# A change to a kernel

A Trainium2 kernel in Tile for eight cores. Each change is traced through the code before it is run; then its result is given, and at the end why.

## The inputs

From the reference program:

~~~python
kernel_name = 'mk_decoder_preln_d1_seqx_r8_ab15ef'
~~~

The reference program's inputs, by name, type and shape, before any split over the cores:

~~~text
x: bfloat16 [64, 64, 256]
ctx_512: bfloat16 [64, 64, 64]
L0_attn_Wq: bfloat16 [16, 256, 16]
L0_attn_bq: bfloat16 [16, 16]
L0_attn_Wk: bfloat16 [4, 256, 16]
L0_attn_bk: bfloat16 [4, 16]
L0_attn_Wv: bfloat16 [4, 256, 16]
L0_attn_bv: bfloat16 [4, 16]
L0_xattn_Wc: bfloat16 [256, 256]
L0_xattn_bc: bfloat16 [256]
L0_ffn_gate_weight: bfloat16 [64, 256]
L0_ffn_Wg: bfloat16 [64, 176, 256]
L0_ffn_Wu: bfloat16 [64, 176, 256]
L0_ffn_Wd: bfloat16 [64, 256, 176]
L0_ffn_Sg: bfloat16 [352, 256]
L0_ffn_Su: bfloat16 [352, 256]
L0_ffn_Sd: bfloat16 [256, 352]
~~~

## The kernel

This version passes the check below.

~~~python
import numpy as np
import ml_dtypes
import concourse.tile as tile
from concourse import bass, mybir
from concourse.libnrt import ArmIdentity, get_fabric
BF = mybir.dt.bfloat16
F32 = mybir.dt.float32
F16 = mybir.dt.float16
I32 = mybir.dt.int32
ALU = mybir.AluOpType
AF = mybir.ActivationFunctionType
AX = mybir.AxisListType
GROUPS = [list(range(8))]
NT = 4
WLOW = 150
SKEW = 12
NEG = -1.0e30
def input_shard_spec():
    c = ("core_a", "core_b", "hbm")
    return {
        "L0_ffn_Wg": (c, None, None),
        "L0_ffn_Wu": (c, None, None),
        "L0_ffn_Wd": (c, None, None),
    }
def enc(u):
    return np.where(u < 2048, u - 2048, u - 2047)
class Blob:
    def __init__(self):
        self.parts = []
        self.at = {}
        self.n = 0
    def add(self, name, arr):
        a = np.zeros((128, arr.shape[1]), np.float32)
        a[: arr.shape[0]] = arr
        self.parts.append(a)
        self.at[name] = (self.n, arr.shape[0], arr.shape[1])
        self.n += arr.shape[1]
    def array(self):
        return np.concatenate(self.parts, axis=1)
def make_blobs():
    p = np.arange(128)
    f0, b0, f1, h1 = Blob(), Blob(), Blob(), Blob()
    f0.add("ident_f", np.eye(128))
    gm = np.zeros((128, 4))
    gm[p, (p % 64) // 16] = 0.25
    f0.add("gmask", gm)
    vm = np.zeros((128, 2))
    vm[p, p // 64] = 1.0
    f0.add("vmask", vm)
    b0.add("idup", (p[:, None] % 64 == p[None, :] % 64).astype(np.float32))
    q = np.arange(64)
    mq = np.where(q[None, :] > q[:, None], NEG, 0.0)
    b0.add("maskq", np.tile(mq, (2, 1)))
    mk = np.where(q[:, None] > q[None, :], NEG, 0.0)
    b0.add("maskk", np.tile(mk, (2, 1)))
    sel = np.zeros((128, 2, 2, 128))
    for half in range(2):
        for m in range(2):
            for pp in range(2):
                for g2 in range(2):
                    sel[64 * half + m * 4 + 2 * pp + g2, m, pp, 64 * g2:64 * g2 + 64] = -1.0
    b0.add("sel", sel.reshape(128, 512))
    r32 = np.arange(32)
    j, e = r32 // 8, r32 % 8
    f1.add("lt", ((e[:, None] == e[None, :]) & (j[:, None] < j[None, :])).astype(np.float32))
    f1.add("ta", (e[:, None] == e[None, :]).astype(np.float32))
    f1.add("e8", (e[:, None] == np.arange(8)[None, :]).astype(np.float32))
    kk = np.arange(96)
    kch, ke = kk // 8, kk % 8
    f1.add("md", (ke[:, None] == np.arange(8)[None, :]).astype(np.float32))
    ma = np.zeros((96, 6))
    ma[kk, ke // 2] = 1.0
    ma[kk, 4 + ke // 4] = 1.0
    f1.add("ma", ma)
    f1.add("d8", np.tile(np.eye(8).reshape(1, 64), (128, 1)))
    sa = np.zeros((96, 2, 8, 128))
    for cl in range(8):
        c = kch * 8 + cl
        for i in range(96):
            if c[i] < 64:
                sa[i, 0, cl, 64 * (ke[i] % 2) + c[i]] = 1.0
            else:
                sa[i, 1, cl, 32 * (ke[i] % 4) + c[i] - 64] = 1.0
    h1.add("sa", sa.reshape(96, 2048))
    for h in range(2):
        ue = np.zeros((128, 8, 4, 4))
        for qq in range(4):
            for jj in range(4):
                n = 512 * (4 * h + jj) + 64 * (2 * qq + p // 64) + p % 64
                ue[:, :, qq, jj] = enc(n)[:, None]
        h1.add("uenc%d" % h, ue.reshape(128, 128))
    return f0, b0, f1, h1
def make_core_tables():
    p = np.arange(128)
    tid = np.zeros((8, 128, 4), np.float32)
    for r in range(8):
        for t in range(4):
            tid[r, :, t] = 512 * (2 * t + p // 64) + 64 * r + p % 64
    it = np.zeros((2, 8, 2, 128), np.float32)
    for h in range(2):
        for r in range(8):
            for t in range(2):
                it[h, r, t] = enc(512 * (4 * h + 2 * t + p // 64) + 64 * r + p % 64)
    return tid, it.reshape(2, 2048).astype(np.float16)
def kernel(tc: tile.TileContext, ins: dict, outs: list) -> None:
    nc = tc.nc
    out = outs[0]
    V, S, P, T, Y = nc.vector, nc.scalar, nc.gpsimd, nc.tensor, nc.sync
    pid = nc.sync.partition_id()
    from contextlib import ExitStack
    with ExitStack() as es:
        cp = es.enter_context(tc.tile_pool(name="cp", bufs=1))
        wk = es.enter_context(tc.tile_pool(name="wk", bufs=4))
        lt = es.enter_context(tc.tile_pool(name="lt", bufs=1))
        dr = es.enter_context(tc.tile_pool(name="dr", bufs=1, space=bass.MemoryType.DRAM))
        psA = es.enter_context(tc.tile_pool(name="psA", bufs=2, space=bass.MemoryType.PSUM))
        psB = es.enter_context(tc.tile_pool(name="psB", bufs=2, space=bass.MemoryType.PSUM))
        psC = es.enter_context(tc.tile_pool(name="psC", bufs=2, space=bass.MemoryType.PSUM))
        rw = es.enter_context(tc.tile_pool(name="rw", bufs=1))
        rx_cm = tc.tile_pool(name="rx", bufs=1)
        rx = rx_cm.__enter__()
        def pb(shape, dt=F32):
            return psB.tile(shape, dt, tag="b", name="pb")
        def pc(shape, dt=F32):
            return psC.tile(shape, dt, tag="c", name="pc")
        def pa(shape, dt=F32):
            return psA.tile(shape, dt, tag="a", name="pa")
        cs = {}
        def blob(name, b, dt, eng):
            npdt = {BF: ml_dtypes.bfloat16, F16: np.float16, F32: np.float32}[dt]
            t = cp.tile([128, b.n], dt, name="c_" + name)
            d = nc.inline_tensor(b.array().astype(npdt), name="k_" + name)
            eng.dma_start(out=t[:], in_=d[:])
            for k, (o, rows, n) in b.at.items():
                cs[k] = t[0:rows, o:o + n]
        f0, b0, f1, h1 = make_blobs()
        wq_b = cp.tile([128, 16, 2, 16], BF, name="wq_b")
        wk_b = cp.tile([128, 4, 2, 16], BF, name="wk_b")
        wv_b = cp.tile([128, 4, 2, 16], BF, name="wv_b")
        xt = cp.tile([128, NT, 256], BF, name="xt")
        cx = rw.tile([128, NT, 2, 64], BF, name="cx")
        cv = rw.tile([128, 8, 64], BF, name="cv")
        xv = ins["x"][:].rearrange("(t c r) s e -> c r s t e", r=8, c=2)
        cxv = ins["ctx_512"][:].rearrange("(t c r) s e -> c r s t e", r=8, c=2)
        cvv = ins["ctx_512"][:].rearrange("(b r) s e -> r s b e", r=8)
        blob("f0", f0, F32, S)
        Y.dma_start(out=xt[0:64, :, :], in_=xv[0, bass.ds(pid, 1)].rearrange("r s t e -> s (r t) e"))
        S.dma_start(out=wk_b[:], in_=ins["L0_attn_Wk"][:].rearrange("h (p k) d -> p h (k d)", k=2))
        Y.dma_start(out=xt[64:128, :, :], in_=xv[1, bass.ds(pid, 1)].rearrange("r s t e -> s (r t) e"))
        S.dma_start(out=wv_b[:], in_=ins["L0_attn_Wv"][:].rearrange("h (p k) d -> p h (k d)", k=2))
        S.dma_start(out=wq_b[:], in_=ins["L0_attn_Wq"][:].rearrange("h (p k) d -> p h (k d)", k=2))
        warm = cp.tile([128, 1], F32, name="warm")
        V.memset(warm[:], 0.0)
        S.activation(warm[:], warm[:], AF.Exp)
        bqk = cp.tile([128, 3], BF, name="bqk")
        bqv = ins["L0_attn_bq"][:].rearrange("(g m i) (d o) -> m i g d o", m=2, i=2, o=1)
        for m in range(2):
            for i in range(2):
                P.dma_start(out=bqk[64 * i:64 * i + 64, m:m + 1], in_=bqv[m, i])
        bkv = ins["L0_attn_bk"][:].rearrange("h (d o) -> (h d) o", o=1)
        for i in range(2):
            P.dma_start(out=bqk[64 * i:64 * i + 64, 2:3], in_=bkv)
        bvr = cp.tile([128, 64], BF, name="bvr")
        Y.dma_start(out=bvr[:], in_=ins["L0_attn_bv"][:].rearrange("(o h) d -> o (h d)", o=1).to_broadcast([128, 64]))
        blob("b0", b0, BF, Y)
        for c in range(2):
            Y.dma_start(out=cx[64 * c:64 * c + 64, :, 0, :], in_=cxv[c, bass.ds(pid, 1)].rearrange("r s t e -> s (r t) e"))
        for h in range(2):
            Y.dma_start(out=cv[64 * h:64 * h + 64, :, :], in_=cvv[bass.ds(pid, 1)].rearrange("r s b e -> s (r b) e"))
        wc_b = rw.tile([128, 2, 256], BF, name="wc_b")
        Y.dma_start(out=wc_b[:], in_=ins["L0_xattn_Wc"][:].rearrange("(a p) i -> p a i", p=128))
        bcr = cp.tile([1, 256], BF, name="bcr")
        Y.dma_start(out=bcr[:], in_=ins["L0_xattn_bc"][:].rearrange("(o h) -> o h", o=1))
        gt_b = cp.tile([64, 256], BF, name="gt_b")
        Y.dma_start(out=gt_b[:], in_=ins["L0_ffn_gate_weight"][:])
        sg_b = rw.tile([88, 2, 4, 256], BF, name="sg_b")
        Y.dma_start(out=sg_b[:, 0], in_=ins["L0_ffn_Sg"][:].rearrange("(a p) i -> p a i", p=88))
        Y.dma_start(out=sg_b[:, 1], in_=ins["L0_ffn_Su"][:].rearrange("(a p) i -> p a i", p=88))
        sd_b = rw.tile([128, 2, 352], BF, name="sd_b")
        Y.dma_start(out=sd_b[:], in_=ins["L0_ffn_Sd"][:].rearrange("(a p) i -> p a i", p=128))
        tidt, itt = make_core_tables()
        tid_d = nc.inline_tensor(tidt, name="k_tid")
        it_d = nc.inline_tensor(itt, name="k_it")
        wg_b = rx.tile([88, 2, 16, 256], BF, name="wg_b")
        wd_b = rx.tile([128, 16, 176], BF, name="wd_b")
        Y.dma_start(out=wg_b[:, 0], in_=ins["L0_ffn_Wg"][:].rearrange("e (a p) i -> p (e a) i", p=88))
        Y.dma_start(out=wg_b[:, 1], in_=ins["L0_ffn_Wu"][:].rearrange("e (a p) i -> p (e a) i", p=88))
        Y.dma_start(out=wd_b[:], in_=ins["L0_ffn_Wd"][:].rearrange("e (a p) i -> p (e a) i", p=128))
        blob("f1", f1, F32, Y)
        blob("h1", h1, F16, Y)
        tid = cp.tile([128, 4], F32, name="tid")
        Y.dma_start(out=tid[:], in_=tid_d[bass.ds(pid, 1), :, :].rearrange("r p t -> (r p) t"))
        it = cp.tile([128, 2048], F16, name="it")
        Y.dma_start(out=it[:], in_=it_d[0:1, :].to_broadcast([128, 2048]))
        idf = cs["ident_f"]
        idb = cp.tile([128, 128], BF, name="idb")
        idh = cp.tile([128, 128], F16, name="idh")
        ones = cp.tile([128, 128], BF, name="ones")
        mhalf = cp.tile([128, 1], F32, name="mhalf")
        V.memset(mhalf[:], -0.5)
        bias = cp.tile([128, 256], BF, name="bias")
        wq = cp.tile([128, 2, 256], BF, name="wq")
        wkv = cp.tile([128, 2, 192], BF, name="wkv")
        bqf = cp.tile([128, 2], F32, name="bqf")
        bkg = cp.tile([128, 4], F32, name="bkg")
        xb = cp.tile([128, NT, 256], F32, name="xb")
        mts = []
        for i in range(4):
            m_ = cp.tile([128, 128], F32, name=f"mt{i}")
            V.memset(m_[:], 0.0)
            mts.append(m_)
        V.memset(ones[:], 1.0)
        V.memset(bias[:], 0.0)
        for k in range(2):
            for dup in range(2):
                V.tensor_copy(wkv[:, k, 64 * dup:64 * dup + 64].rearrange("e (h d) -> e h d", d=16), wk_b[:, :, k, :])
            V.tensor_copy(wkv[:, k, 128:192].rearrange("e (h d) -> e h d", d=16), wv_b[:, :, k, :])
        V.tensor_copy(idb[:], idf)
        V.tensor_copy(idh[:], idf)
        for k in range(2):
            V.tensor_copy(wq[:, k, :].rearrange("e (i g d) -> e i g d", i=4, g=4), wq_b[:].rearrange("e (g i) k d -> e i k g d", i=4)[:, :, k])
        V.tensor_copy(bqf[:], bqk[:, 0:2])
        V.tensor_scalar(out=bkg[:], in0=cs["gmask"], scalar1=bqk[:, 2:3], scalar2=None, op0=ALU.mult)
        vb1 = cp.tile([128, 8, 2, 2, 17], F16, name="vb1")
        vb2 = cp.tile([128, 8, 2, 2, 17], F16, name="vb2")
        for vb in (vb1, vb2):
            P.tensor_copy(vb[:, :, :, :, 16], cs["vmask"].unsqueeze(1).unsqueeze(1).to_broadcast([128, 8, 2, 2]))
        kb2 = cp.tile([128, 8, 4, 64], F16, name="kb2")
        wcT = cp.tile([128, 2, 256], BF, name="wcT")
        gtT = cp.tile([128, 2, 64], F32, name="gtT")
        sgT = cp.tile([128, 2, 2, 352], BF, name="sgT")
        sdT = cp.tile([88, 4, 256], BF, name="sdT")
        def mask_k(dst, src, bk):
            for g in range(4):
                if bk:
                    S.activation(dst[:, :, g, :], src, AF.Identity, scale=cs["gmask"][:, g:g + 1], bias=bkg[:, g:g + 1])
                else:
                    S.activation(dst[:, :, g, :], src, AF.Copy, scale=cs["gmask"][:, g:g + 1])
        def setup_x():
            V.tensor_copy(bias[0:1, :], bcr[:])
        def add_bv(t):
            P.tensor_tensor(out=xb[:, t].rearrange("p (g i d) -> p g i d", g=4, i=4), in0=xt[:, t].rearrange("p (g i d) -> p g i d", g=4, i=4),
                            in1=bvr[:].rearrange("p (g d) -> p g d", g=4).unsqueeze(2).to_broadcast([128, 4, 4, 16]), op=ALU.add)
        def setup_cross():
            for t in range(NT):
                P.tensor_copy(cx[:, t, 1, :], cx[:, t, 0, :])
            for t in range(NT):
                pt = pb([128, 128], BF)
                T.transpose(pt[:], cx[:, t].rearrange("p a d -> p (a d)"), idb[:])
                mask_k(kb2[:, 2 * t:2 * t + 2], pt[:].rearrange("p (c k) -> p c k", c=2), False)
            for b in range(8):
                P.tensor_tensor(out=vb2[:, b, :, :, 0:16], in0=cv[:, b].rearrange("p (a g d) -> p a g d", a=2, g=2),
                                in1=cs["vmask"].unsqueeze(1).unsqueeze(3).to_broadcast([128, 2, 2, 16]), op=ALU.mult)
            for i in range(2):
                pt = pb([128, 256], BF)
                for o in range(2):
                    T.transpose(pt[:, 128 * o:128 * o + 128], wc_b[:, o, 128 * i:128 * i + 128], idb[:])
                S.copy(wcT[:, i, :], pt[:])
        def setup_router():
            pt = pb([128, 2, 64], BF)
            for i in range(2):
                T.transpose(pt[:, i, :], gt_b[:, 128 * i:128 * i + 128], idb[0:64, 0:64])
            S.copy(gtT[:], pt[:])
        def setup_shared():
            for gu in range(2):
                pt = pb([128, 2, 352], BF)
                for i in range(2):
                    for a in range(4):
                        T.transpose(pt[:, i, 88 * a:88 * a + 88], sg_b[:, gu, a, 128 * i:128 * i + 128], idb[0:88, 0:88])
                S.copy(sgT[:, gu], pt[:])
            pt = pb([88, 4, 256], BF)
            for a in range(4):
                for o in range(2):
                    T.transpose(pt[:, a, 128 * o:128 * o + 128], sd_b[:, o, 88 * a:88 * a + 88], idb[:])
            S.mul(sdT[:], pt[:], 0.5)
        mi = [0]
        def attn_core(qT, kb, vb, causal):
            sc = pa([128, 2, 2, 256])
            halves = [slice(64 * h, 64 * h + 64) for h in range(2)]
            if causal:
                for h, r in enumerate(halves):
                    T.matmul(sc[:, h].rearrange("p m (g k) -> p (m g) k", g=4), lhsT=cs["idup"][r, :], rhs=cs["maskq"][r, :].unsqueeze(1).to_broadcast([64, 8, 64]), start=True, stop=False, skip_group_check=True)
            for m in range(2):
                for h, r in enumerate(halves):
                    for c in range(2):
                        T.matmul(sc[64 * c:64 * c + 64, h, m, :], lhsT=qT[r, m, 64 * c:64 * c + 64], rhs=kb[r, c, :, :].rearrange("p g k -> p (g k)"),
                                 start=(not causal and m == 0), stop=True, skip_group_check=True)
            mt = mts[mi[0] % 4]
            mi[0] += 1
            V.tensor_reduce(out=mt[:].rearrange("p (h x) -> p h x", h=2)[:, :, 0:8],
                            in_=sc[:].rearrange("p h m (g k) -> p h (m g) k", g=4), axis=AX.X, op=ALU.max)
            yield
            mp = pb([128, 128])
            T.transpose(mp[:], mt[:], idf)
            mT = wk.tile([128, 128], BF, tag="mT", name="mT")
            S.copy(mT[:], mp[:])
            yield
            st = pa([128, 2, 2, 2, 2, 64])
            if causal:
                for h, r in enumerate(halves):
                    T.matmul(st[:, h].rearrange("p c a m q -> p (c a m) q"), lhsT=cs["idup"][r, :], rhs=cs["maskk"][r, :].unsqueeze(1).to_broadcast([64, 8, 64]), start=True, stop=False, skip_group_check=True)
            for pp in range(2):
                for m in range(2):
                    for h, r in enumerate(halves):
                        T.matmul(st[:, h, :, pp, m, :], lhsT=cs["sel"][r, (m * 2 + pp) * 128:(m * 2 + pp) * 128 + 128],
                                 rhs=mT[r, :].rearrange("p (c q) -> p c q", c=2), start=(not causal and pp == 0 and m == 0), stop=False, skip_group_check=True)
            for c in range(2):
                for pp in range(2):
                    for h, r in enumerate(halves):
                        T.matmul(st[:, h, c, pp], lhsT=kb[r, c, 2 * pp:2 * pp + 2, :].rearrange("p g k -> p (g k)"),
                                 rhs=qT[r, :, 64 * c:64 * c + 64], start=False, stop=True, skip_group_check=True)
            pT = wk.tile([128, 2, 2, 2, 2, 64], F16, tag="pT", name="pT", bufs=3)
            S.activation(pT[:], st[:], AF.Exp)
            yield
            o = pb([128, 2, 2, 2, 2, 17])
            for h in range(2):
                for pp in range(2):
                    for m in range(2):
                        for c in range(2):
                            T.matmul(o[64 * c:64 * c + 64, pp, :, m, h, :], lhsT=pT[:, h, c, pp, m, :],
                                     rhs=vb[:, c, pp].rearrange("p g d -> p (g d)"), start=True, stop=True, skip_group_check=True)
            ov = o[:].rearrange("p a g m h d -> p (a g m h) d")
            rs = wk.tile([128, 16], F32, tag="rs", name="rs")
            V.reciprocal(rs[:], ov[:, :, 16])
            on = wk.tile([128, 256], F32, tag="on", name="on", bufs=2)
            V.tensor_tensor(out=on[:].rearrange("p (h d) -> p h d", d=16), in0=ov[:, :, 0:16], in1=rs[:].unsqueeze(2).to_broadcast([128, 16, 16]), op=ALU.mult)
            return on
        def layernorm(x, out):
            st = wk.tile([128, 6], F32, tag="bst", name="bst")
            V.bn_stats(st[:], x)
            mv = wk.tile([128, 2], F32, tag="bmv", name="bmv")
            V.bn_aggr(mv[:], st[:])
            rstd = wk.tile([128, 1], F32, tag="rstd", name="rstd")
            V.tensor_scalar(out=rstd[:], in0=mv[:, 1:2], scalar1=1e-5, scalar2=None, op0=ALU.add)
            P.tensor_tensor(out=rstd[:], in0=rstd[:], in1=mhalf[:], op=ALU.pow)
            oa_, ia_ = out(x)
            V.tensor_scalar(out=oa_, in0=ia_, scalar1=mv[:, 0:1], scalar2=rstd[:], op0=ALU.subtract, op1=ALU.mult)
        def split(pt):
            hi = wk.tile([128, 2, 128], BF, tag="hi", name="hi")
            S.copy(hi[:], pt[:])
            lo = wk.tile([128, 2, 128], BF, tag="lo", name="lo")
            V.tensor_tensor(out=lo[:], in0=pt[:], in1=hi[:], op=ALU.subtract)
            return hi, lo
        x2 = cp.tile([128, NT, 256], F32, name="x2")
        acs = cp.tile([88, NT, 4, 128], BF, name="acs")
        h3b = cp.tile([128, NT, 256], BF, name="h3b")
        W = cp.tile([128, NT, 64], F32, name="W")
        WT = cp.tile([64, 8, 64], F32, name="WT")
        def attn_tile(t, first=False):
            xn = wk.tile([128, 256], F32, tag="xn", name="xn", bufs=3)
            layernorm(xt[:, t, :], lambda x: (xn[:], x))
            if first:
                setup_x()
            yield
            pt = pb([128, 2, 128])
            for k in range(2):
                T.transpose(pt[:, k, :], xn[:].rearrange("p (f k) -> p k f", k=2)[:, k, :], idf)
            xs = split(pt)
            yield
            add_bv(t)
            pq = pb([128, 512])
            for m in range(3):
                for k in range(2):
                    for x_ in range(2):
                        T.matmul(pq[:, 128 * m:128 * m + 128], lhsT=wq[:, k, 128 * m:128 * m + 128] if m < 2 else wkv[:, k, 0:128], rhs=xs[x_][:, k, :],
                                 start=(m == 0 and k == 0 and x_ == 0), stop=(k == 1 and x_ == 1), skip_group_check=True)
            for c in range(2):
                for k in range(2):
                    for x_ in range(2):
                        for d in range(2):
                            T.matmul(pq[64 * d:64 * d + 64, 384 + 64 * c:448 + 64 * c], lhsT=xs[x_][:, k, 64 * c:64 * c + 64], rhs=wkv[:, k, 128:192],
                                     start=False, stop=(k == 1 and x_ == 1), skip_group_check=True)
            qT = wk.tile([128, 2, 128], F16, tag="qT", name="qT")
            for m in range(2):
                S.activation(qT[:, m, :], pq[:, 128 * m:128 * m + 128], AF.Identity, bias=bqf[:, m:m + 1])
            kb = wk.tile([128, 2, 4, 64], F16, tag="kb", name="kb")
            mask_k(kb, pq[:, 256:384].rearrange("p (c k) -> p c k", c=2), True)
            for c in range(2):
                V.tensor_tensor(out=vb1[:, 2 * t + c, :, :, 0:16], in0=pq[:, 384 + 64 * c:448 + 64 * c].rearrange("p (a g d) -> p a g d", a=2, g=2),
                                in1=cs["vmask"].unsqueeze(1).unsqueeze(3).to_broadcast([128, 2, 2, 16]), op=ALU.mult)
            yield
            on = yield from attn_core(qT, kb, vb1[:, 2 * t:2 * t + 2], True)
            yield
            x1 = wk.tile([128, 256], F32, tag="x1", name="x1")
            P.tensor_tensor(out=x1[:], in0=on[:], in1=xb[:, t, :], op=ALU.add)
            if first:
                setup_cross()
            x2n = wk.tile([128, 256], F16, tag="x2n", name="x2n")
            layernorm(x1[:], lambda x: (x2n[:].rearrange("p (i g d) -> p g i d", i=4, g=4), x.rearrange("p (g i d) -> p g i d", i=4, g=4)))
            yield
            pt = pb([128, 2, 128], F16)
            for m in range(2):
                T.transpose(pt[:, m, :], x2n[:, 128 * m:128 * m + 128], idh[:])
            qT = wk.tile([128, 2, 128], F16, tag="qT", name="qT")
            S.copy(qT[:], pt[:])
            yield
            on = yield from attn_core(qT, kb2[:, 2 * t:2 * t + 2], vb2[:, 2 * t:2 * t + 2], False)
            yield
            pt = pb([128, 2, 128])
            for k in range(2):
                T.transpose(pt[:, k, :], on[:, 128 * k:128 * k + 128], idf)
            os = split(pt)
            yield
            px = pb([128, 256])
            T.matmul(px[:], lhsT=ones[:], rhs=bias[:], start=True, stop=False)
            for k in range(2):
                for x_ in range(2):
                    T.matmul(px[:], lhsT=os[x_][:, k, :], rhs=wcT[:, k, :], start=False, stop=(k == 1 and x_ == 1))
            V.tensor_tensor(out=x2[:, t, :], in0=px[:], in1=x1[:], op=ALU.add)
            yield
            if first:
                setup_router()
                setup_shared()
            h3 = wk.tile([128, 256], F32, tag="xn", name="h3", bufs=3)
            layernorm(x2[:, t, :], lambda x: (h3[:], x))
            P.tensor_copy(h3b[:, t, :], h3[:])
            yield
            pt = pb([128, 2, 128])
            for k in range(2):
                T.transpose(pt[:, k, :], h3[:, 128 * k:128 * k + 128], idf)
            h3T = wk.tile([128, 2, 128], F32, tag="h3T", name="h3T", bufs=3)
            S.copy(h3T[:], pt[:])
            h3Tb = wk.tile([128, 2, 128], BF, tag="h3Tb", name="h3Tb")
            S.copy(h3Tb[:], pt[:])
            yield
            pl = pb([128, 64])
            for k in range(2):
                T.matmul(pl[:], lhsT=h3T[:, k, :], rhs=gtT[:, k, :], start=(k == 0), stop=(k == 1))
            g8 = wk.tile([128, 8], F32, tag="g8", name="g8")
            V.tensor_reduce(out=g8[:], in_=pl[:].rearrange("p (g e) -> p g e", g=8), axis=AX.X, op=ALU.max)
            s8 = wk.tile([128, 8], F32, tag="s8", name="s8")
            V.max(s8[:], g8[:])
            nm = wk.tile([128, 1], F32, tag="nm", name="nm")
            V.tensor_scalar(out=nm[:], in0=s8[:, 0:1], scalar1=-1.0, scalar2=None, op0=ALU.mult)
            ex = wk.tile([128, 64], F32, tag="ex", name="ex")
            sm = wk.tile([128, 1], F32, tag="sm", name="sm")
            S.activation(ex[:], pl[:], AF.Exp, bias=nm[:], accum_out=sm[:])
            gmk = wk.tile([128, 8], F32, tag="gmk", name="gmk")
            V.tensor_scalar(out=gmk[:], in0=g8[:], scalar1=s8[:, 2:3], scalar2=None, op0=ALU.is_ge)
            tm = wk.tile([128, 64], F32, tag="tm", name="tm")
            V.tensor_tensor(out=tm[:].rearrange("p (g e) -> p g e", g=8), in0=ex[:].rearrange("p (g e) -> p g e", g=8),
                            in1=gmk[:].unsqueeze(2).to_broadcast([128, 8, 8]), op=ALU.mult)
            t8 = wk.tile([128, 8], F32, tag="t8", name="t8")
            V.max(t8[:], tm[:])
            rsm = wk.tile([128, 1], F32, tag="rsm", name="rsm")
            V.reciprocal(rsm[:], sm[:])
            w0 = wk.tile([128, 64], F32, tag="w0", name="w0")
            V.scalar_tensor_tensor(out=w0[:], in0=tm[:], scalar=t8[:, 5:6], in1=tm[:], op0=ALU.is_ge, op1=ALU.mult)
            V.tensor_scalar(out=W[:, t, :], in0=w0[:], scalar1=rsm[:], scalar2=None, op0=ALU.mult)
            yield
            pt = pb([64, 128])
            T.transpose(pt[:], W[:, t, :], idf)
            S.copy(WT[:, 2 * t:2 * t + 2, :], pt[:].rearrange("e (c s) -> e c s", c=2))
            yield
            pg, pu = pb([88, 4, 128]), pb([88, 4, 128])
            for gu, dst in ((0, pg), (1, pu)):
                for a in range(4):
                    for k in range(2):
                        T.matmul(dst[:, a, :], lhsT=sgT[:, gu, k, 88 * a:88 * a + 88], rhs=h3Tb[:, k, :], start=(k == 0), stop=(k == 1), skip_group_check=True)
            th = wk.tile([88, 4, 128], F32, tag="th", name="th", bufs=2)
            S.activation(th[:], pg[:], AF.Tanh, scale=0.5)
            V.scalar_tensor_tensor(out=th[:], in0=th[:], scalar=1.0, in1=pg[:], op0=ALU.add, op1=ALU.mult)
            V.tensor_tensor(out=acs[:, t], in0=th[:], in1=pu[:], op=ALU.mult)
        hbuf = dr.tile([4096, 256], BF, name="hbuf")
        wxs = [cp.tile([32, 8, 64], F32, name="wx%d" % h) for h in range(2)]
        def exchange(h):
            with tc.collective(replica_groups=GROUPS, shared_outs=[wxs[h][:]], sems=1) as cc:
                n = 0
                for jl in range(4):
                    n += cc.remote_dma_broadcast_einops(wxs[h][8 * jl:8 * jl + 8], WT[:, 4 * h + jl, :], remote_sem=cc.sems[0], rearrange="R (S e) s -> S e R s")
                cc.wait_inc(cc.sems[0], n, acquire=[wxs[h][:]])
            hv = hbuf[2048 * h:2048 * h + 2048, :]
            hj = hv.rearrange("(j r s) f -> j r s f", j=4, r=8)
            with tc.collective(replica_groups=GROUPS, shared_outs=[hv], sems=1) as cc:
                n = 0
                for jl in range(4):
                    c, t = jl % 2, 2 * h + jl // 2
                    n += cc.remote_dma_broadcast_einops(hj[jl], h3b[64 * c:64 * c + 64, t, :], remote_sem=cc.sems[0], repeat="R p f -> S R p f")
                cc.wait_inc(cc.sems[0], n, acquire=[hv])
        Ms, cums, rcs, pos_ = [], [], [], []
        st8 = cp.tile([32, 4], F32, name="st8")
        def positions(h):
            wxf = wxs[h][:].rearrange("p r s -> p (r s)")
            M = cp.tile([32, 512], F16, name="M%d" % h)
            rc = cp.tile([32, 1], F32, name="rc%d" % h)
            V.tensor_scalar(out=M[:], in0=wxf, scalar1=0.0, scalar2=0.0, op0=ALU.is_gt, op1=ALU.add, accum_out=rc[:])
            po = pb([32, 2])
            T.matmul(po[:, 0:1], lhsT=cs["lt"], rhs=rc[:], start=True, stop=(h == 0), skip_group_check=True)
            T.matmul(po[:, 1:2], lhsT=cs["ta"], rhs=rc[:], start=False, stop=(h == 0), skip_group_check=True)
            if h:
                T.matmul(po[:, 0:1], lhsT=cs["ta"], rhs=rcs[0][:], start=False, stop=True, skip_group_check=True)
                T.matmul(po[:, 1:2], lhsT=cs["ta"], rhs=rcs[0][:], start=False, stop=True, skip_group_check=True)
            bt = cp.tile([32, 2], F32, name="bt%d" % h)
            V.tensor_copy(bt[:], po[:])
            cum = cp.tile([32, 512], F32, name="cum%d" % h)
            V.tensor_tensor_scan(out=cum[:], data0=M[:], data1=M[:], initial=bt[:, 0:1], op0=ALU.add, op1=ALU.max)
            junk = wk.tile([32, 512], F32, tag="junk", name="junk", bufs=1)
            V.tensor_scalar(out=junk[:], in0=cum[:], scalar1=95.0, scalar2=0.0, op0=ALU.is_lt, op1=ALU.add, accum_out=st8[:, h:h + 1])
            junk = wk.tile([32, 512], F32, tag="junk", name="junk", bufs=1)
            V.tensor_scalar(out=junk[:], in0=cum[:], scalar1=bt[:, 1:2], scalar2=0.0, op0=ALU.is_lt, op1=ALU.add, accum_out=st8[:, 2 + h:3 + h])
            Ms.append(M)
            cums.append(cum)
            rcs.append(rc)
            pos_.append(bt)
        wgT = cp.tile([128, 8, 2, 2, 176], BF, name="wgT")
        wdT = cp.tile([88, 8, 2, 256], BF, name="wdT")
        def weights():
            for e in range(8):
                with tc.high_priority(offset=-WLOW):
                    pt = pc([128, 2, 2, 176], BF)
                    for gu in range(2):
                        for k in range(2):
                            for a in range(2):
                                T.transpose(pt[:, gu, k, 88 * a:88 * a + 88], wg_b[:, gu, 2 * e + a, 128 * k:128 * k + 128], idb[0:88, 0:88])
                    V.tensor_copy(wgT[:, e], pt[:])
                yield
                with tc.high_priority(offset=-WLOW):
                    pt = pc([88, 2, 256], BF)
                    for a in range(2):
                        for o in range(2):
                            T.transpose(pt[:, a, 128 * o:128 * o + 128], wd_b[:, 2 * e + o, 88 * a:88 * a + 88], idb[:])
                    S.mul(wdT[:, e], pt[:], 0.5)
                yield
        def silu(dst, pg, shape, tag):
            th = wk.tile(shape, F32, tag=tag, name=tag, bufs=2)
            S.activation(th[:], pg[:, 0], AF.Tanh, scale=0.5)
            V.scalar_tensor_tensor(out=th[:], in0=th[:], scalar=1.0, in1=pg[:, 0], op0=ALU.add, op1=ALU.mult)
            V.tensor_tensor(out=dst, in0=th[:], in1=pg[:, 1], op=ALU.mult)
        I16 = mybir.dt.int16
        def experts(h):
            wxf = wxs[h][:].rearrange("p r s -> p (r s)")
            sl = lt.tile([32, 512], F32, name="sl")
            V.scalar_tensor_tensor(out=sl[:], in0=cums[h][:], scalar=95.0, in1=Ms[h][:], op0=ALU.is_le, op1=ALU.mult)
            wm = lt.tile([32, 512], F32, name="wm")
            V.tensor_tensor(out=wm[:], in0=sl[:], in1=wxf, op=ALU.mult)
            V.tensor_tensor(out=sl[:], in0=sl[:], in1=cums[h][:], op=ALU.mult)
            ptt = pc([128, 2, 4, 32])
            for q in range(4):
                T.transpose(ptt[:, 0, q, :], sl[:, 128 * q:128 * q + 128], idf[0:32, 0:32])
                T.transpose(ptt[:, 1, q, :], wm[:, 128 * q:128 * q + 128], idf[0:32, 0:32])
            yield
            perm = [ptt[:, i].rearrange("p q (j e) -> p q j e", e=8) for i in range(2)]
            def eqj(t):
                return t.rearrange("p (e q j) -> p q j e", e=8, q=4)
            s1 = lt.tile([128, 128], F32, name="s1")
            V.tensor_copy(eqj(s1[:]), perm[0])
            w16 = lt.tile([128, 128], F16, name="w16")
            S.copy(eqj(w16[:]), perm[1])
            ch = lt.tile([128, 128], I16, name="ch")
            V.tensor_scalar(out=ch[:], in0=s1[:], scalar1=0.125, scalar2=-0.5625, op0=ALU.mult, op1=ALU.add)
            cl = lt.tile([128, 128], F16, name="cl")
            V.scalar_tensor_tensor(out=cl[:], in0=ch[:], scalar=-8.0, in1=s1[:], op0=ALU.mult, op1=ALU.add)
            oa = lt.tile([128, 12, 128], F16, name="oa")
            for c in range(12):
                V.tensor_scalar(out=oa[:, c, :], in0=ch[:], scalar1=float(c), scalar2=None, op0=ALU.is_equal)
            ob = lt.tile([128, 8, 128], F16, name="ob")
            for c in range(8):
                V.tensor_scalar(out=ob[:, c, :], in0=cl[:], scalar1=float(c + 1), scalar2=None, op0=ALU.is_equal)
            bv = lt.tile([128, 2, 8, 128], F16, name="bv")
            V.tensor_tensor(out=bv[:, 0], in0=ob[:], in1=cs["uenc%d" % h].unsqueeze(1).to_broadcast([128, 8, 128]), op=ALU.mult)
            V.tensor_tensor(out=bv[:, 1], in0=ob[:], in1=w16[:].unsqueeze(1).to_broadcast([128, 8, 128]), op=ALU.mult)
            yield
            plist = pc([96, 16, 8])
            oav = oa[:].rearrange("p c (e x) -> p (c e) x", e=8)
            bvv = bv[:].rearrange("p v c (e x) -> p (v c e) x", e=8)
            for i in range(16):
                T.matmul(plist[:].rearrange("p x e -> p (x e)"), lhsT=oav[:, :, i], rhs=bvv[:, :, i], start=(i == 0), stop=(i == 15))
            dl = lt.tile([96, 16, 8], F32, name="dl")
            V.tensor_tensor(out=dl[:], in0=plist[:], in1=cs["md"].unsqueeze(1).to_broadcast([96, 16, 8]), op=ALU.mult)
            dv = lt.tile([96, 16], F32, name="dv")
            V.tensor_reduce(out=dv[:], in_=dl[:], axis=AX.X, op=ALU.add)
            da = lt.tile([96, 6, 16], F16, name="da")
            V.tensor_tensor(out=da[:], in0=dv[:].unsqueeze(1).to_broadcast([96, 6, 16]), in1=cs["ma"].unsqueeze(2).to_broadcast([96, 6, 16]), op=ALU.mult)
            yield
            plo = pc([128, 6, 2])
            dav = da[:].rearrange("p a (v l) -> p a v l", v=2)
            sav = cs["sa"].rearrange("p (b l x) -> p b l x", b=2, l=8)
            for part, a0, a1 in ((0, 0, 4), (1, 4, 6)):
                for l in range(8):
                    T.matmul(plo[:, a0:a1, :], lhsT=sav[:, part, l, :], rhs=dav[:, a0:a1, :, l], start=(l == 0 and part == 0), stop=(l == 7), skip_group_check=True)
            tk = lt.tile([128, 6, 2], F32, name="tk")
            V.tensor_copy(tk[:], plo[:])
            ige = lt.tile([128, 6], F32, name="ige")
            V.tensor_scalar(out=ige[:], in0=tk[:, :, 0], scalar1=0.0, scalar2=None, op0=ALU.is_ge)
            idx = lt.tile([128, 6], I32, name="idx")
            V.scalar_tensor_tensor(out=idx[:], in0=tk[:, :, 0], scalar=2048.0, in1=ige[:], op0=ALU.add, op1=ALU.subtract)
            xe = lt.tile([128, 2, 8, 96], BF, name="xe")
            for a in range(6):
                gt = wk.tile([128, 256], BF, tag="gt", name="gt", bufs=6)
                P.indirect_dma_start(out=gt[:], out_offset=None, in_=hbuf[0:2048 * (h + 1), :], in_offset=bass.IndirectOffsetOnAxis(ap=idx[:, a:a + 1], axis=0))
                yield
                pt = pc([128, 2, 128], BF)
                for k in range(2):
                    T.transpose(pt[:, k, :], gt[:, 128 * k:128 * k + 128], idb[:])
                if a < 4:
                    V.tensor_copy(xe[:, :, 2 * a:2 * a + 2, 0:64], pt[:].rearrange("p k (e c) -> p k e c", e=2))
                else:
                    V.tensor_copy(xe[:, :, 4 * (a - 4):4 * (a - 4) + 4, 64:96], pt[:].rearrange("p k (e c) -> p k e c", e=4))
            ae = lt.tile([88, 8, 2, 96], BF, name="ae")
            for e in range(8):
                yield
                pg = pc([88, 2, 2, 96])
                for gu in range(2):
                    for a in range(2):
                        for k in range(2):
                            T.matmul(pg[:, gu, a, :], lhsT=wgT[:, e, gu, k, 88 * a:88 * a + 88], rhs=xe[:, k, e, :], start=(k == 0), stop=(k == 1), skip_group_check=True)
                silu(ae[:, e], pg, [88, 2, 96], "the")
            oe = lt.tile([128, 6, 256], BF, name="oe")
            for a in range(6):
                yield
                px = pc([128, 256])
                n_e, w0_, w1_, sz = (2, 0, 64, 64) if a < 4 else (4, 64, 96, 32)
                e0 = 2 * a if a < 4 else 4 * (a - 4)
                for i in range(n_e):
                    for m in range(2):
                        T.matmul(px[sz * i:sz * i + sz, :], lhsT=ae[:, e0 + i, m, w0_:w1_], rhs=wdT[:, e0 + i, m, :], start=(m == 0), stop=(m == 1), skip_group_check=True)
                S.copy(oe[:, a, :], px[:])
            for g in range(4):
                yield
                py = pa([128, 4, 256])
                for a in range(6):
                    oh = wk.tile([128, 512], F16, tag="oh", name="oh", bufs=8)
                    V.tensor_scalar(out=oh[:], in0=it[:, 512 * g:512 * g + 512], scalar1=tk[:, a, 0:1], scalar2=tk[:, a, 1:2], op0=ALU.is_equal, op1=ALU.mult)
                    for i in range(4):
                        T.matmul(py[:, i, :], lhsT=oh[:, 128 * i:128 * i + 128], rhs=oe[:, a, :],
                                 start=(a == 0 and i % 2 == 0), stop=(a == 5), skip_group_check=True)
                S.copy(ys[h][:, 2 * g:2 * g + 2, :].rearrange("p r x -> p (r x)"), py[:].rearrange("p a f -> p (a f)"))
        def run(gens):
            live = list(gens)
            while live:
                for g in list(live):
                    try:
                        next(g)
                    except StopIteration:
                        live.remove(g)
        def after(n, g):
            for _ in range(n):
                yield
            yield from g
        def first_half():
            a, b = attn_tile(0, first=True), attn_tile(1)
            live = [a, b]
            while live:
                for g in list(live):
                    try:
                        next(g)
                    except StopIteration:
                        live.remove(g)
                yield
        ys, yrs, rs_, la_ = [], [], [], []
        ones32 = cp.tile([32, 128], F32, name="ones32")
        P.memset(ones32[:], 1.0)
        fli = cp.tile([1, 1], I32, name="fli")
        def late_buffers():
            rx_cm.__exit__(None, None, None)
            la = es.enter_context(tc.tile_pool(name="la", bufs=1, reuse_waits="tile"))
            la_.append(la)
            ys.extend([la.tile([128, 8, 512], BF, name="y%d" % h) for h in range(2)])
            yrs.extend([cp.tile([128, 8, 512], BF, name="yr0"), la.tile([128, 8, 512], BF, name="yr1")])
            P.memset(ys[1][:], 0.0)
            res = dr.tile([8, NT, 128, 256], BF, name="res")
            rs_.append(res)
            for r in range(0, 8, 4):
                Y.dma_start(out=res[r:r + 4].rearrange("r t p f -> p (r t) f"), in_=ys[1][:].rearrange("p r (t f) -> p (r t) f", t=2))
        def half_a():
            yield from first_half()
            exchange(0)
            yield
            positions(0)
            flag_a()
            yield
            late_buffers()
            yield from experts(0)
        def flag_a():
            fl = cp.tile([32, 1], F32, name="fl")
            V.tensor_scalar(out=fl[:], in0=pos_[0][:, 1:2], scalar1=95.0, scalar2=None, op0=ALU.is_lt)
            pf = pb([1, 1])
            T.matmul(pf[:], lhsT=fl[:], rhs=ones32[:, 0:1], start=True, stop=True)
            V.tensor_copy(fli[:], pf[:])
        run([half_a(), after(SKEW, attn_tile(2)), after(SKEW, attn_tile(3)), after(5, weights())])
        exchange(1)
        positions(1)
        p8 = pb([8, 4])
        T.matmul(p8[:, 0:1], lhsT=cs["e8"], rhs=rcs[1][:], start=True, stop=True, skip_group_check=True)
        T.matmul(p8[:, 1:3], lhsT=cs["e8"], rhs=st8[:, 2:4], start=False, stop=True, skip_group_check=True)
        l8 = cp.tile([8, 4], F32, name="l8")
        V.tensor_copy(l8[:, 0:3], p8[:, 0:3])
        V.tensor_scalar(out=l8[:, 0:1], in0=l8[:, 0:1], scalar1=0.0, scalar2=None, op0=ALU.is_gt)
        V.scalar_tensor_tensor(out=l8[:, 3:4], in0=l8[:, 2:3], scalar=2048.0, in1=l8[:, 1:2], op0=ALU.add, op1=ALU.subtract)
        i95 = cp.tile([8, 1], I32, name="i95")
        V.scalar_tensor_tensor(out=i95[:], in0=l8[:, 3:4], scalar=l8[:, 0:1], in1=l8[:, 1:2], op0=ALU.mult, op1=ALU.add)
        g95 = cp.tile([8, 256], BF, name="g95")
        P.indirect_dma_start(out=g95[:], out_offset=None, in_=hbuf[:, :], in_offset=bass.IndirectOffsetOnAxis(ap=i95[:, 0:1], axis=0))
        c95 = cp.tile([32, 2, 8], F32, name="c95")
        for h in range(2):
            V.tensor_scalar(out=c95[:, h, :], in0=cs["e8"], scalar1=st8[:, h:h + 1], scalar2=None, op0=ALU.mult)
        pth = pb([128, 8])
        for h in range(2):
            T.matmul(pth[:], lhsT=ones32[:], rhs=c95[:, h, :], start=(h == 0), stop=(h == 1))
        thr = cp.tile([128, 8], F32, name="thr")
        V.tensor_copy(thr[:], pth[:])
        thra = cp.tile([128, 8, 8], F32, name="thra")
        with tc.collective(replica_groups=GROUPS, shared_outs=[thra[:]], sems=1) as cc:
            n = cc.remote_dma_broadcast_einops(thra[:], thr[:], remote_sem=cc.sems[0], repeat="R p f -> S p R f")
            cc.wait_inc(cc.sems[0], n, acquire=[thra[:]])
        def send(h):
            with tc.collective(replica_groups=GROUPS, shared_outs=[yrs[h][:]], sems=1) as cc:
                n = cc.remote_dma_broadcast_einops(yrs[h][:], ys[h][:], remote_sem=cc.sems[0], rearrange="R p S f -> S p R f")
                cc.wait_inc(cc.sems[0], n, acquire=[yrs[h][:]])
        send(0)
        x95 = cp.tile([128, 2, 8], BF, name="x95")
        pt = pb([128, 2, 8], BF)
        for k in range(2):
            T.transpose(pt[:, k, :], g95[:, 128 * k:128 * k + 128], idb[0:8, 0:8])
        V.tensor_copy(x95[:], pt[:])
        pg = pb([88, 2, 2, 8])
        for e in range(8):
            for gu in range(2):
                for a in range(2):
                    for k in range(2):
                        T.matmul(pg[:, gu, a, e:e + 1], lhsT=wgT[:, e, gu, k, 88 * a:88 * a + 88], rhs=x95[:, k, e:e + 1], start=(k == 0 and e == 0 and gu == 0 and a == 0), stop=(k == 1), skip_group_check=True)
        a95 = cp.tile([88, 2, 8], F32, name="a95")
        silu(a95[:], pg, [88, 2, 8], "th95")
        ad = cp.tile([88, 2, 8, 8], BF, name="ad")
        V.tensor_tensor(out=ad[:], in0=a95[:].unsqueeze(3).to_broadcast([88, 2, 8, 8]),
                        in1=cs["d8"][0:88].rearrange("p (a b) -> p a b", a=8).unsqueeze(1).to_broadcast([88, 2, 8, 8]), op=ALU.mult)
        px = pb([8, 256])
        for e in range(8):
            for m in range(2):
                T.matmul(px[:], lhsT=ad[:, m, e, :], rhs=wdT[:, e, m, :], start=(e == 0 and m == 0), stop=(e == 7 and m == 1))
        oe95 = cp.tile([8, 256], BF, name="oe95")
        S.copy(oe95[:], px[:])
        o95 = cp.tile([64, 256], BF, name="o95")
        with tc.collective(replica_groups=GROUPS, shared_outs=[o95[:]], sems=1) as cc:
            n = cc.remote_dma_broadcast_einops(o95[:], oe95[:], remote_sem=cc.sems[0], repeat="R p f -> S (R p) f")
            cc.wait_inc(cc.sems[0], n, acquire=[o95[:]])
        flag = nc.values_load(fli[0:1, 0:1], min_val=0, max_val=32)
        with tc.If(flag > 0):
            Y.dma_start(out=it[:], in_=it_d[1:2, :].to_broadcast([128, 2048]))
            run([experts(1)])
        send(1)
        wov = cp.tile([128, NT, 64], F32, name="wov")
        pw = pb([64, 512])
        for t in range(NT):
            V.scalar_tensor_tensor(out=wov[:, t, :], in0=thra[:].rearrange("p r e -> p (r e)"), scalar=tid[:, t:t + 1],
                                   in1=W[:, t, :], op0=ALU.is_lt, op1=ALU.mult)
            T.transpose(pw[:, 128 * t:128 * t + 128], wov[:, t, :], idf)
        wovT = cp.tile([64, 512], F16, name="wovT")
        S.copy(wovT[:], pw[:])
        py = pa([128, NT, 256])
        for t in range(NT):
            for a in range(4):
                T.matmul(py[:, t, :], lhsT=acs[:, t, a, :], rhs=sdT[:, a, :], start=(a == 0 and t % 2 == 0), stop=False, skip_group_check=True)
        for h in range(2):
            for r in range(8):
                T.matmul(py[:, 2 * h:2 * h + 2, :].rearrange("p t f -> p (t f)"), lhsT=idb[:], rhs=yrs[h][:, r, :], start=False, stop=False, skip_group_check=True)
        for t in range(NT):
            T.matmul(py[:, t, :], lhsT=wovT[:, 128 * t:128 * t + 128], rhs=o95[:], start=False, stop=True, skip_group_check=True)
        fo = la_[0].tile([128, NT, 256], BF, name="fo")
        for t in range(NT):
            V.tensor_tensor(out=fo[:, t, :], in0=py[:, t, :], in1=x2[:, t, :], op=ALU.add)
        res = rs_[0]
        place = {ArmIdentity(k, n=128).logical: ArmIdentity(k, n=128).pa for k in range(128)}
        def mask(a, b):
            return get_fabric().get_dma_mask(a.rid, int(a.se_id), b.rid, int(b.se_id))
        with tc.collective(replica_groups=GROUPS, shared_outs=[res[:]], sems=1) as cc:
            for arm in tc.SwitchCoreId([mybir.EngineType.Pool], n=128):
                lr = arm.logical % 8
                b0_ = arm.logical - lr
                dst = place[b0_]
                cc.remote_dma(res[lr].rearrange("t p f -> p t f"), fo[:], remote_sem=cc.sems[0],
                              pid=dst.pnc, routing_id=dst.rid, dma_engine_mask=mask(arm.pa, dst))
                if lr == 0:
                    tot = sum(bin(mask(place[b0_ + k], dst)).count("1") for k in range(8))
                    cc.wait_inc(cc.sems[0], tot, acquire=[res[:]])
        ov = out[:].rearrange("(t c r) s e -> t r c (s e)", r=8, c=2)
        rv = res[:].rearrange("r t (c s) f -> t r c (s f)", c=2)
        for t in range(NT):
            (Y if t % 2 else S).dma_start(out=ov[t], in_=rv[t])
~~~

## The check

Each version is built for the chip and then run in the instruction-level simulator with its race detector on. The run must end, and the outputs must be finite and agree with the reference within bounds. A version can fail by a data race, a semaphore race, a deadlock, NaN or inf, wrong values, a read of memory that it has not written, or a refusal by the build. The simulator fills memory that was never written with NaN and refuses most reads of bytes that still belong to an earlier tile. Tile gives a tile its slot at its first write; tiles of one tag take their slots in the order in which the code first writes them, while other ready work may be reordered; a deadlock over slots is found when the kernel is built.

## Change 1, to the kernel above

~~~diff
--- before.py
+++ after.py
@@ -13,7 +13,7 @@
 GROUPS = [list(range(8))]
 NT = 4
 WLOW = 150
-SKEW = 12
+SKEW = 6
 NEG = -1.0e30
 def input_shard_spec():
     c = ("core_a", "core_b", "hbm")
~~~

### Trace

1. The diff has one hunk: `SKEW = 12` becomes `SKEW = 6`. It is used only in `after(SKEW, attn_tile(2))` and `after(SKEW, attn_tile(3))`. No shape, index, bank size or semaphore changes. What changes is the code order in which tiles 2 and 3 interleave with tiles 0 and 1, so the first-write order changes within the tags `"b"` (psB, 2 slots) and `"a"` (psA, 2), and relative to these the writes of `"on"` (2), `"pT"` (3), `"xn"` (3), and `mts` move while keeping their own order.

2. Segments of `attn_tile`, cut at its yields: 1 `xn`; 2 transpose and split; 3 `pq`; 4 `sc`; 5 `mp`; 6 `st`, `pT`; 7 `o`, `on`; 8 `x1`; 9 `qT`; 10 `sc`; 11 `mp`; 12 `st`, `pT`; 13 `o`, `on`; 14 `pt` from `on`, split; 15 `px`; 16 `h3`; 17 `h3T`; 18 router; 19 `WT`; 20 shared expert. `first_half` steps tiles 0 and 1 together, so in round k both run segment k. `after(6, ...)` yields six times, so tiles 2 and 3 run segment k-6 in round k. Before the change it was k-12.

3. First trips: round 7 has tiles 0 and 1 at segment 7 and tiles 2 and 3 at segment 1. `xn` has 3 slots; `xn` of tiles 0 and 1 was last read in round 2, so both new ones find room without a later writer.

4. Round 10: four `sc` tiles in tag `"a"`, two slots. Each is freed by its `V.tensor_reduce` into `mt`. `mi` runs 2, 3 for tiles 0, 1 and then 4, 5 for tiles 2, 3, giving `mts[0]` and `mts[1]`, last read by `mp` in round 5. Does `mt` reuse block anything? No, those readers are earlier in the code, and the unused columns stay zero.

5. Round 12: four `pT`, three slots. The fourth waits for the first to be released by the `o` matmuls of tile 0 in round 13. That `o` needs tag `"b"`, whose preceding tiles are the four `mp` of round 11, each freed by `S.copy(mT[:], mp[:])`. `mT` has four slots, and its preceding users have readers already earlier in order. The wait resolves.

6. Round 13 is the critical trip: tiles 0 and 1 are at segment 13 (second attention) and tiles 2 and 3 at segment 7 (first attention). Both segments do `o = pb(...)` and then `on = wk.tile([128, 256], F32, tag="on", name="on", bufs=2)`. Order in tag `"b"`: o0, o1, o2, o3. Order in tag `"on"`: on0, on1, on2, on3. The `on` tiles of tiles 0 and 1 from round 7 were read by `x1` in round 8, so on0 and on1 take both slots, and o0 and o1 are released.

7. Then o2 and o3 are first written into the two `"b"` slots; their inputs `pT` and `vb1` are ready. Who releases o2? Its last reader is the `V.tensor_tensor` that writes on2. on2 needs a slot, which means the release of on0 or on1.

8. Who releases on0? Round 14, segment 14 of tile 0: `pt = pb([128, 2, 128])`, then `T.transpose(pt[:, k, :], on[:, 128 * k:128 * k + 128], idf)`. This `pt` is the next tile of tag `"b"` after o3. Its first write needs the slot of o2 or o3. on1 is released only by the `pt` of tile 1, one place later.

9. Can reordering let `pt` go ahead of o2? Tiles of one tag are first written in code order, so o2 and o3 precede it. Can o3 leave first? Its last reader writes on3, behind on2 in tag `"on"`. The ring is closed: on2 waits for on0, on0 waits for `pt`, `pt` waits for o2, and o2 waits for on2. The weights generator uses psC and frees nothing here.

10. Does the same ring exist at 12? There, segment 7 of tiles 2 and 3 fell in round 19, beside segment 19 of tiles 0 and 1, and segment 13 fell in round 25. At most two `on` tiles were outstanding whenever a `pt` had to release one. With both pairs in first attention no ring would form either, since `x1` frees `on` on gpsimd with no PSUM slot; the overlap 13 against 7 is what matters.

11. Weighing: the slot cycle in round 13 is fixed by code order and slot counts (2 and 2), independent of timing, and is found when slots are assigned at the build. No race or wrong value can be met before it. The forecast is a deadlock over tags `"on"` and `"b"`.

Verdict before the run: it deadlocks (chance of passing: 4 in 100).

### Result

The version deadlocked.

~~~text
concourse.bass_interp.DeadlockException: Deadlock detected!
Tile pb_938 (needed by I-939, InstMatmult from kernel.py::401) is waiting for a slot of tag 'b' of pool 'psB' (bufs=2); all of that tag's slots are held by pb_890, pb_911.
Tile on_909 (needed by I-910, InstTensorTensor from kernel.py::326) is waiting for a slot of tag 'on' (without tag= or offset=, a tile's tag is its name) of pool 'wk' (bufs=2); all of that tag's slots are held by on_867, on_888.
If the tiles on a line above must be live at the same time, raise bufs= for their tag or give some of them another tag.
Core 0, ins I-931, InstTensorTensor from kernel.py::326 deadlocked waiting for instruction I-910, InstTensorTensor from kernel.py::326 to start in instruction I-931
Core 0, ins I-940, InstMatmult from kernel.py::401 deadlocked waiting for instruction I-939, InstMatmult from kernel.py::401 to start in instruction I-940
Core 0, ins I-942, InstTensorCopy from kernel.py::340 deadlocked waiting for instruction I-940, InstMatmult from kernel.py::401 to complete in instruction I-942
Core 0, ins I-942, InstTensorCopy from kernel.py::340 deadlocked waiting for instruction I-939, InstMatmult from kernel.py::401 to complete in instruction I-942
Core 0, ins I-944, InstTensorTensor from kernel.py::342 deadlocked waiting for instruction I-940, InstMatmult from kernel.py::401 to complete in instruction I-944
Core 0, ins I-944, InstTensorTensor from kernel.py::342 deadlocked waiting for instruction I-942, InstTensorCopy from kernel.py::340 to complete in instruction I-944
Core 0, ins I-944, InstTensorTensor from kernel.py::342 deadlocked waiting for instruction I-939, InstMatmult from kernel.py::401 to complete in instruction I-944
Core 0, ins I-946, InstMatmult from kernel.py::401 deadlocked waiting for instruction I-939, InstMatmult from kernel.py::401 to start in instruction I-946
Core 0, ins I-947, InstMatmult from kernel.py::401 deadlocked waiting for instruction I-939, InstMatmult f
~~~

## Trying a fix

Steps 6 to 9 found it: pb_938 is the transpose tile, pb_890 and pb_911 are o2 and o3; on_909 waits behind on_867 and on_888. One more `on` slot opens the ring. One `oh` slot of 1024 bytes pays for it, leaving the SBUF total unchanged.

~~~diff
--- before.py
+++ after.py
@@ -323,5 +323,5 @@
             rs = wk.tile([128, 16], F32, tag="rs", name="rs")
             V.reciprocal(rs[:], ov[:, :, 16])
-            on = wk.tile([128, 256], F32, tag="on", name="on", bufs=2)
+            on = wk.tile([128, 256], F32, tag="on", name="on", bufs=3)
             V.tensor_tensor(out=on[:].rearrange("p (h d) -> p h d", d=16), in0=ov[:, :, 0:16], in1=rs[:].unsqueeze(2).to_broadcast([128, 16, 16]), op=ALU.mult)
             return on
@@ -620,5 +620,5 @@
                 py = pa([128, 4, 256])
                 for a in range(6):
-                    oh = wk.tile([128, 512], F16, tag="oh", name="oh", bufs=8)
+                    oh = wk.tile([128, 512], F16, tag="oh", name="oh", bufs=7)
                     V.tensor_scalar(out=oh[:], in0=it[:, 512 * g:512 * g + 512], scalar1=tk[:, a, 0:1], scalar2=tk[:, a, 1:2], op0=ALU.is_equal, op1=ALU.mult)
                     for i in range(4):
~~~

on2 takes the third slot, o2 leaves, tile 0's `pt` takes its bank and frees on0, and on3 then releases o3. In later rounds `x1`, `qT`, `kb` and `mT` keep at most four live tiles, which their slots hold. Seven `oh` slots form no ring, because the matmuls into `py` free each, and a `py` that has no slot yet waits only for earlier tiles of tag `"a"`, none of which needs a later `oh`. The remaining risk is a second ring or a race in the new order that the deadlock hid; it weighs little. Chance of passing: 90 in 100.

The patched version passed the check.

The pass confirms that a third `on` slot cures the fault with `SKEW = 6` kept and no order added; the patched version was not run on a chip. Because both hunks ran together, the run does not show that `oh` had to shrink, nor that the larger `on` fits without it. The patch gives up one `oh` slot, so at most seven masks can be prepared ahead of the matmuls into `py`. A third slot for tag `b` would open the ring too, but the PSUM pools already fill the eight banks (four for psA, two each for psB and psC), so another pool would have to give up space.

## Why change 1 failed

The deciding rule is that tiles of one tag are first written in code order; it is the check's rule, applied to two slots in each of two tags. A slot whose release needs a later tile of another tag closes a ring when that tag's slots wait on the first.

With `SKEW = 12` the same lines were safe: in round 13 only tiles 0 and 1 wrote `o` and `on`, while tiles 2 and 3 ran segment 1.

On a chip. The build stops while the instructions are being ordered, so no program exists and nothing reaches a chip.

The trace in hindsight. Steps 6 to 9 decided it and hold: the message shows the two tags and four holders that they predicted. The build's deadlock settles the question in step 9 whether `pt` could overtake o2, and it fits step 5, that four `pT` tiles in three slots do not stop the build first. The patched version passed with three `on` slots, fewer than the four such tiles of round 13, since one more is enough for o2 to leave and `pt` to follow. No step rested on unseen lines.

To carry over. When a change shifts the interleaving of pipelined generators, list per round the first writes of each shared tag and check whether a tile's release needs a slot of a second tag whose holders wait on the first.
